# A change to a kernel

A Trainium2 kernel in Tile for eight cores. Each change is traced through the code before it is run; then its result is given, and at the end why.

## The reference

~~~python
import numpy as np
import jax
import jax.numpy as jnp
def _softmax(x, axis=-1):
    return jax.nn.softmax(x, axis=axis)
def _gelu(x):
    return jax.nn.gelu(x, approximate=True)
def _silu(x):
    return jax.nn.silu(x)
def _sigmoid(x):
    return jax.nn.sigmoid(x)
def _layernorm(x, axis=-1, eps=1e-05):
    m = jnp.mean(x, axis=axis, keepdims=True)
    v = jnp.var(x, axis=axis, keepdims=True)
    return (x - m) / jnp.sqrt(v + eps)
def _scatter_add(tgt, idx, src, axis=0):
    return tgt.at[idx].add(src)
def _segment_sum(src, seg, n):
    return jax.ops.segment_sum(src, seg, n)
kernel_name = 'mk_xattn_ffn_d1_seqx_r4_f7fc60'
def setup_float32(seed: int=0):
    np.random.seed(seed)
    _w = jnp.asarray
    def _rec_inputs():
        import jax
        import jax.numpy as jnp
        _rk = jax.random.key(0)
        x = -0.0003929 + 0.9999 * jax.random.normal(jax.random.fold_in(_rk, 1), (4, 1024, 256), jnp.float32)
        _lenS = 1024 - jax.random.randint(jax.random.fold_in(_rk, 7), (4,), 0, max(1, 1024 // 4) + 1, jnp.int32)
        _lenS2 = 154 - jax.random.randint(jax.random.fold_in(_rk, 8), (4,), 0, max(1, 154 // 4) + 1, jnp.int32)
        _ctx_768P = jax.random.normal(jax.random.fold_in(_rk, 11), (4, 16, 192), jnp.float32)
        _ctx_768c = jax.random.dirichlet(jax.random.fold_in(_rk, 511), 0.3 * jnp.ones((16,), jnp.float32), (4, 154))
        _ctx_768t = jnp.einsum('bsk,bkd->bsd', _ctx_768c, _ctx_768P)
        _ctx_768t = _ctx_768t * jax.lax.rsqrt(jnp.mean(jnp.square(_ctx_768t)) + 1e-12) * 0.953939
        ctx_768 = -0.00055796 + 0.999787 * (_ctx_768t + 0.3 * jax.random.normal(jax.random.fold_in(_rk, 611), (4, 154, 192), jnp.float32))
        return (x, ctx_768)
    x, ctx_768 = _rec_inputs()
    def _L0_xattn_setup():
        import jax, jax.numpy as jnp
        import numpy as np
        HEADS = 16
        DIM_HEAD = 64
        SCALE = DIM_HEAD ** (-0.5)
        key = jax.random.key(0)
        ks = jax.random.split(key, 6)
        B, N, C = (4, 1024, 256)
        M, Cc = (128, 192)
        inner = HEADS * DIM_HEAD
        s = lambda d: d ** (-0.5)
        return {'x': jax.random.normal(ks[0], (B, N, C), jnp.float32), 'context': jax.random.normal(ks[1], (B, M, Cc), jnp.float32), 'Wq': jax.random.normal(ks[2], (C, inner), jnp.float32) * s(C), 'Wk': jax.random.normal(ks[3], (Cc, inner), jnp.float32) * s(Cc), 'Wv': jax.random.normal(ks[4], (Cc, inner), jnp.float32) * s(Cc), 'Wo': jax.random.normal(ks[5], (inner, C), jnp.float32) * s(inner), 'bo': jnp.zeros((C,), jnp.float32)}
    _L0_xattn_all = _L0_xattn_setup()
    _L0_xattn_in = {k: v for k, v in _L0_xattn_all.items() if k in ('Wq', 'Wk', 'Wv', 'Wo', 'bo')}
    del _L0_xattn_all
    def _L0_ffn_setup():
        import jax, jax.numpy as jnp
        import numpy as np
        BLOCK = 16
        _GRID = jnp.array([0.0, 0.5, 1.0, 1.5, 2.0, 3.0, 4.0, 6.0], dtype=jnp.float32)
        _MID = jnp.array([0.25, 0.75, 1.25, 1.75, 2.5, 3.5, 5.0], dtype=jnp.float32)
        def fp4_quant_dequant(x):
            shape = x.shape
            xb = x.reshape(shape[:-1] + (shape[-1] // BLOCK, BLOCK))
            scale = jnp.max(jnp.abs(xb), axis=-1, keepdims=True) / 6.0
            scale = jnp.maximum(scale, jnp.float32(1e-12))
            xn = xb / scale
            idx = jnp.searchsorted(_MID, jnp.abs(xn))
            q = _GRID[idx] * jnp.sign(xn) * scale
            return q.reshape(shape)
        def fp4_linear(x, w):
            xq = fp4_quant_dequant(x)
            wq = fp4_quant_dequant(w)
            return jnp.einsum('bsk,nk->bsn', xq, wq)
        key = jax.random.key(0)
        k1, k2, k3, k4 = jax.random.split(key, 4)
        H, I = (256, 704)
        x = jax.random.normal(k1, (4, 1024, H), dtype=jnp.float32)
        w_gate = jax.random.normal(k2, (I, H), dtype=jnp.float32) * 0.02
        w_up = jax.random.normal(k3, (I, H), dtype=jnp.float32) * 0.02
        w_down = jax.random.normal(k4, (H, I), dtype=jnp.float32) * 0.02
        return {'x': x, 'w_gate': w_gate, 'w_up': w_up, 'w_down': w_down}
    _L0_ffn_all = _L0_ffn_setup()
    _L0_ffn_in = {k: v for k, v in _L0_ffn_all.items() if k in ('w_gate', 'w_up', 'w_down')}
    del _L0_ffn_all
    return {'x': x, 'ctx_768': ctx_768, 'L0_xattn_Wq': _L0_xattn_in['Wq'], 'L0_xattn_Wk': _L0_xattn_in['Wk'], 'L0_xattn_Wv': _L0_xattn_in['Wv'], 'L0_xattn_Wo': _L0_xattn_in['Wo'], 'L0_xattn_bo': _L0_xattn_in['bo'], 'L0_ffn_w_gate': _L0_ffn_in['w_gate'], 'L0_ffn_w_up': _L0_ffn_in['w_up'], 'L0_ffn_w_down': _L0_ffn_in['w_down']}
def reference_float32(x, ctx_768, L0_xattn_Wq, L0_xattn_Wk, L0_xattn_Wv, L0_xattn_Wo, L0_xattn_bo, L0_ffn_w_gate, L0_ffn_w_up, L0_ffn_w_down):
    import jax
    import jax.numpy as jnp
    def _L0_xattn_ref(x, context, Wq, Wk, Wv, Wo, bo):
        import jax, jax.numpy as jnp
        import numpy as np
        HEADS = 16
        DIM_HEAD = 64
        SCALE = DIM_HEAD ** (-0.5)
        B, N, _ = x.shape
        M = context.shape[1]
        q = (x @ Wq).reshape(B, N, HEADS, DIM_HEAD).transpose(0, 2, 1, 3)
        k = (context @ Wk).reshape(B, M, HEADS, DIM_HEAD).transpose(0, 2, 1, 3)
        v = (context @ Wv).reshape(B, M, HEADS, DIM_HEAD).transpose(0, 2, 1, 3)
        dots = jnp.einsum('bhnd,bhmd->bhnm', q, k) * SCALE
        attn = jax.nn.softmax(dots, axis=-1)
        out = jnp.einsum('bhnm,bhmd->bhnd', attn, v)
        out = out.transpose(0, 2, 1, 3).reshape(B, N, HEADS * DIM_HEAD)
        return out @ Wo + bo
    def _L0_ffn_ref(x, w_gate, w_up, w_down):
        import jax, jax.numpy as jnp
        import numpy as np
        BLOCK = 16
        _GRID = jnp.array([0.0, 0.5, 1.0, 1.5, 2.0, 3.0, 4.0, 6.0], dtype=jnp.float32)
        _MID = jnp.array([0.25, 0.75, 1.25, 1.75, 2.5, 3.5, 5.0], dtype=jnp.float32)
        def fp4_quant_dequant(x):
            shape = x.shape
            xb = x.reshape(shape[:-1] + (shape[-1] // BLOCK, BLOCK))
            scale = jnp.max(jnp.abs(xb), axis=-1, keepdims=True) / 6.0
            scale = jnp.maximum(scale, jnp.float32(1e-12))
            xn = xb / scale
            idx = jnp.searchsorted(_MID, jnp.abs(xn))
            q = _GRID[idx] * jnp.sign(xn) * scale
            return q.reshape(shape)
        def fp4_linear(x, w):
            xq = fp4_quant_dequant(x)
            wq = fp4_quant_dequant(w)
            return jnp.einsum('bsk,nk->bsn', xq, wq)
        gate = fp4_linear(x, w_gate)
        y = fp4_linear(x, w_up)
        h = jax.nn.silu(gate) * y
        return fp4_linear(h, w_down)
    x = x + _L0_xattn_ref(_layernorm(x, axis=-1), ctx_768, L0_xattn_Wq, L0_xattn_Wk, L0_xattn_Wv, L0_xattn_Wo, L0_xattn_bo)
    x = x + _L0_ffn_ref(_layernorm(x, axis=-1), L0_ffn_w_gate, L0_ffn_w_up, L0_ffn_w_down)
    return x
_drawn_inputs = setup_float32
def setup_float32(seed=0):
    import zlib
    import numpy as np
    out = dict(_drawn_inputs(seed))
    spreads = {'L0_xattn_bo': (0.0, 0.1)}
    factors = {}
    for name, (base, spread) in spreads.items():
        noise = np.random.default_rng([zlib.crc32(name.encode()), seed]).standard_normal(out[name].shape)
        drawn = base * np.exp(spread * noise) if base else spread * noise
        out[name] = jnp.asarray(drawn.astype(out[name].dtype))
    for name, factor in factors.items():
        out[name] = (out[name] * factor).astype(out[name].dtype)
    return out
def setup_inputs():
    return {k: jnp.asarray(v).astype(jnp.bfloat16) for k, v in setup_float32(0).items()}
def reference(**inputs):
    out = reference_float32(**{k: v.astype(jnp.float32) for k, v in inputs.items()})
    return jax.tree.map(lambda v: v.astype(jnp.bfloat16), out)
~~~

## The kernel

This version passes the check below.

~~~python
from concourse import mybir
import concourse.bass as bass
from concourse.masks import make_identity
from concourse.replica_groups import get_cc_xor_peer_info
F32 = mybir.dt.float32
BF = mybir.dt.bfloat16
U16 = mybir.dt.uint16
I32 = mybir.dt.int32
U32 = mybir.dt.uint32
ALU = mybir.AluOpType
ACT = mybir.ActivationFunctionType
AX = mybir.AxisListType
GROUP = [list(range(8))]
NA, NB, NC, W0, PM = 3, 3, 1, 6, "A"
QA, QB = 11.1 ** 0.5, 1.5 * 2.0 ** 25
OUT, NBC = (1, 0, 2, 3), 1
ORDER = """
    st0 ctxT.p ve0 ctxT.a warm1 K1.p pw0 ap0 K2.p K2.d K1.a xT0.p xT0.d K1.d warm2 q02.p st1 K2.a ctxR q02.a q01.p
    q01.a q00.p w.0 K0.p ve1 q00.a w.1 K0.a VR0.p K3.p d01.p VR0.d w.2 e010.a e011.a w.3 q03.p V1.p pw1 K0.d K3.d
    d02.p V1.a ap1 w.4 warm1 V0.p e020.a q03.d e021.a w.5 d00.p w.6 r00.p V0.a e000.a K3.a xT1.p r01.p xT1.d q11.p
    e001.a r00.a q10.p q11.a av011.p VR1.p d03.p r01.a av011.a q12.p q10.d VR1.d e030.a w.7 q12.d av000.p e031.a
    r10.p av000.a q13.p w.8 w.9 av030.p d12.p r10.a q13.a av020.p e120.a av010.p av030.d av010.a w.10 av001.p
    av020.d d11.p ws.p av031.p e121.a e111.a e110.a r11.p av001.a av021.p d10.p nm0.r nm0 ws.d av031.a pt0.p
    av021.d r11.a pt0.d av110.p nm1.r av111.p av121.p e100.a e101.a nm1 d13.p av111.d pm0.p av110.d pt1.p e131.a
    av120.p av100.p wg.s e130.a av121.a bs0 av120.a pt1.d x10.d av101.p ba0 av130.p pm1.p av130.a av100.d av101.d
    nm2.r av131.p nm2 bs1 pt2.p av131.a ba1 x11.a ve20 pw20 nm3.r nm3 xn0.d gd.0 xn1.d pt2.a xc0.0 warm4 pt3.p
    pm2.p xc0.1 xc0.2 xc0.3 bs2 pt3.a xc0.4 gd.p gd.d xc0.5 ba2 xc0.6 xc0.7 pm3.p bs3 xc0.s xc0.8 ba3 ve21 x12.a
    wg.w warm3 xqT0.p pw21 xqT0.d warm1 g110.p g100.p x13.a g111.p xn3.d g110.a xn2.d g100.a g111.a g101.p g101.a
    IF warm2 g000.p g010.p g000.a xc1.0 xc1.1 xc1.2 hm1.d xc1.3g hc1.0 xc1.4 xc1.s g010.a xc1.5 g001.p hc1.1 xc1.6
    g001.a g011.p hc1.2 xc1.7 hc1.3 g011.a hm0.g xc1.8 hc1.4a hc0.0 warm8 xqT1.p xqT1.a warm2 g210.p hc1.5t hc1.6g
    hc0.1 g311.p g300.p g210.a g310.p g311.a g300.a g301.p hc0.2 hc1.s g310.a g301.a hc0.3 hc0.4 g201.p g201.a
    g211.p hc0.5 g211.a g200.p hc1.7 hc0.6 hc0.s hc0.7g g200.a hc0.8g hc1.8 hm3.d hm2.d ht1.p ht1.a hc3.0 hc2.0
    hc3.1 hc2.1 warm3 dn1.p hc3.2 ht0.p hc3.3g hc2.2 hc2.3 dn1.a os1 hc2.4 ht0.a hc3.s hc3.4a hc2.s warm3 dn0.p
    hc2.5 hc2.6 hc2.7 hc2.8 warm3 ht2.p hc3.5t dn0.a hc3.6 ht2.d warm2 dn2.p dn2.a hc3.7 hc3.8 ht3.p ht3.d warm2
    dn3.p dn3.d
"""
def input_shard_spec():
    eight = ("core_a", "core_b", "hbm")
    return {
        "x": (("core_a", "core_b"), "hbm", None),
        "ctx_768": (("core_a", "core_b"), None, None),
        "L0_ffn_w_gate": (eight, None),
        "L0_ffn_w_up": (eight, None),
        "L0_ffn_w_down": (eight, None),
    }
def kernel(tc, ins, outs):
    nc = tc.nc
    out = outs[0]
    x, ctx = ins["x"], ins["ctx_768"]
    Wq, Wk, Wv = ins["L0_xattn_Wq"], ins["L0_xattn_Wk"], ins["L0_xattn_Wv"]
    Wo, bo = ins["L0_xattn_Wo"], ins["L0_xattn_bo"]
    wg, wu, wd = ins["L0_ffn_w_gate"], ins["L0_ffn_w_up"], ins["L0_ffn_w_down"]
    T, MR = 4, 26
    E = mybir.EngineType
    EPS = 1e-5
    def bcast(ap, n):
        return ap.unsqueeze(len(ap.shape)).broadcast_to(list(ap.shape) + [n])
    with tc.sbuf_pool(name="const", bufs=1) as cp, tc.sbuf_pool(name="work", bufs=2) as wp, \
            tc.tile_pool(name="pd", bufs=NA, space=bass.MemoryType.PSUM) as pd, \
            tc.tile_pool(name="pq", bufs=NB, space=bass.MemoryType.PSUM) as pqa, \
            tc.tile_pool(name="pf", bufs=NC, space=bass.MemoryType.PSUM) as pf, \
            tc.tile_pool(name="pj", bufs=1, space=bass.MemoryType.PSUM) as pjp, \
            nc.allow_low_precision("bf16 working precision"):
        x_sb = cp.tile([128, T, 256], BF, name="x_sb")
        xv = x[0].rearrange("(t p) c -> p t c", p=128)
        ctx_a = cp.tile([128, 192], BF, name="ctx_a")
        ctx_b = cp.tile([MR, 192], BF, name="ctx_b")
        wk_sb = cp.tile([96, 2, 1024], BF, name="wk_sb")
        wq_sb = cp.tile([128, 2, 1024], BF, name="wq_sb")
        wv_sb = cp.tile([96, 2, 1024], BF, name="wv_sb")
        wo_sb = cp.tile([128, 8, 256], BF, name="wo_sb")
        wt = cp.tile([128, 704], BF, name="wt")
        bo_sb = cp.tile([1, 256], BF, name="bo_sb")
        junk = cp.tile([128, 512], BF, name="junk")
        nc.vector.memset(junk[:], 0.0)
        nc.vector.memset(wt[64:128, :], 0.0)
        nc.vector.memset(wt[0:64, 512:704], 0.0)
        nc.sync.dma_start(out=x_sb[:, 0:2], in_=xv[:, 0:2])
        nc.scalar.dma_start(out=ctx_a[:], in_=ctx[0, 0:128, :])
        nc.sync.dma_start(out=ctx_b[:], in_=ctx[0, 128:154, :])
        nc.scalar.dma_start(out=wk_sb[:], in_=Wk.rearrange("(k p) d -> p k d", p=96))
        nc.sync.dma_start(out=x_sb[:, 2:4], in_=xv[:, 2:4])
        nc.sync.dma_start(out=wq_sb[:], in_=Wq.rearrange("(k p) d -> p k d", p=128))
        nc.sync.dma_start(out=wt[0:88, 0:256], in_=wg[:, :])
        nc.sync.dma_start(out=wt[0:88, 256:512], in_=wu[:, :])
        nc.sync.dma_start(out=wt[96:128, :], in_=wd[:, :])
        nc.sync.dma_start(out=wv_sb[:], in_=Wv.rearrange("(k p) d -> p k d", p=96))
        wo_v = Wo.rearrange("(h c e) n -> e h c n", h=16, c=8)
        for e in range(8):
            nc.sync.dma_start(out=wo_sb[16 * e:16 * (e + 1)], in_=wo_v[e])
        nc.sync.dma_start(out=bo_sb[:], in_=bo[:].unsqueeze(0))
        ident = cp.tile([128, 128], BF, name="ident")
        make_identity(nc, ident[:])
        mhalf = cp.tile([128, 1], F32, name="mhalf")
        kR = cp.tile([128, 8, 64], BF, name="kR")
        ctxR = cp.tile([96, 2, 4, 32], BF, name="ctxR")
        vM = cp.tile([128, 16, 65], BF, name="vM")
        vR = cp.tile([128, 4, 4, 65], BF, name="vR")
        w_mine = cp.tile([128, 544], BF, name="w_mine")
        ones = cp.tile([128, 128], BF, name="ones")
        nc.vector.memset(mhalf[:], -0.5)
        nc.vector.memset(kR[:], 0.0)
        nc.vector.memset(ctxR[:], 0.0)
        nc.gpsimd.memset(w_mine[64:128, 512:544], 0.0)
        nc.gpsimd.memset(vR[:], 0.0)
        nc.gpsimd.memset(vM[:, :, 64:65], 1.0)
        for j in range(4):
            nc.gpsimd.memset(vR[32 * j:32 * j + MR, :, j, 64:65], 1.0)
        nc.gpsimd.memset(ones[:], 1.0)
        pj = pjp.tile([128, 512], F32, name="pj")
        ps = {}
        A = {}
        rings = {"A": (pd, "dd"), "B": (pqa, "qa"), "C": (pf, "ff")}
        def alloc(key, ring, shape, dt):
            pool, tag = rings[ring]
            ps[key] = pool.tile(shape, dt, name=tag)
            return ps[key]
        def atom(name):
            def reg(fn):
                A[name] = fn
                return fn
            return reg
        def warm(n):
            for _ in range(n):
                nc.tensor.matmul(pj[:], lhsT=junk[:, 0:128], rhs=junk[:], start=True, stop=True)
        def sb(name, shape, dt):
            return cp.tile(shape, dt, name=name)
        xnT = sb("xnT", [128, 2, 512], BF)
        xn1 = sb("xn1", [128, T, 256], BF)
        mv1 = sb("mv1", [128, T, 2], F32)
        st1 = sb("st1", [128, T, 6], F32)
        ve1 = sb("ve1", [128, T], F32)
        rs1 = sb("rs1", [128, T], F32)
        ctxT = sb("ctxT", [96, 2, 154], BF)
        kT = sb("kT", [128, 8, 128], BF)
        attn = sb("attn", [128, T, 1024], BF)
        qTa = sb("qT", [128, 8, 512], BF)
        etMa = sb("etM", [128, 16, 512], BF)
        etRa = sb("etR", [128, 4, 512], BF)
        qTs = [qTa[:, :, 256 * i:256 * (i + 1)] for i in range(2)]
        etMs = [etMa[:, :, 256 * i:256 * (i + 1)] for i in range(2)]
        etRs = [etRa[:, :, 256 * i:256 * (i + 1)] for i in range(2)]
        rall = sb("rall", [128, T, 16], BF)
        attnU = sb("attnU", [128, T, 65, 16], BF)
        aTs = sb("aT", [128, T, 8, 128], BF)
        x1s = sb("x1s", [128, T, 256], BF)
        o_mine = sb("o_mine", [128, T, 256], BF)
        xn2s = sb("xn2s", [128, T, 256], BF)
        xqs = sb("xqs", [128, T, 256], BF)
        xqTs = sb("xqTs", [128, T, 2, 128], BF)
        gua = sb("gu", [128, T, 2, 704], BF)
        gu = [[gua[:, t, w, :] for w in range(2)] for t in range(T)]
        hsa = sb("hh", [128, T, 704], BF)
        hs = [hsa[:, t, :] for t in range(T)]
        hqs = [sb(f"hq{t}", [128, 704], BF) for t in range(T)]
        hTs = [sb(f"hT{t}", [128, 6, 128], BF) for t in range(T)]
        st2 = sb("st2", [128, T, 6], F32)
        mv2 = sb("mv2", [128, T, 2], F32)
        ve2 = sb("ve2", [128, T], F32)
        rs2 = sb("rs2", [128, T], F32)
        nb2 = sb("nb2", [128, T], F32)
        w_all = sb("w_all", [128, 8, 544], BF)
        w_q = sb("w_q", [128, 704], BF)
        wb = wt[:].rearrange("p (b j) -> p b j", j=16)
        w_amax = sb("w_amax", [128, 44], F32)
        w_s = sb("w_s", [128, 44], F32)
        w_r = sb("w_r", [128, 44], F32)
        w_n = sb("w_n", [128, 704], F32)
        w_m = sb("w_m", [128, 704], F32)
        ok = [sb(f"ok{i}", [128, 64], F32) for i in range(2)]
        ok2 = sb("ok2", [128, 64], BF)
        cnt = sb("cnt", [1, 1], I32)
        warm(W0)
        @atom("ctxT.p")
        def _():
            tp = alloc("ctxT", "C", [128, 2, 256], BF)
            for k in range(2):
                nc.tensor.transpose(tp[0:96, k, 0:128], ctx_a[:, k * 96:(k + 1) * 96], ident[:])
                nc.tensor.transpose(tp[0:96, k, 128:154], ctx_b[:, k * 96:(k + 1) * 96], ident[0:MR, 0:MR])
        @atom("ctxT.a")
        def _():
            nc.scalar.copy(ctxT[:], ps["ctxT"][0:96, :, 0:154])
        @atom("ctxR")
        def _():
            for k in range(2):
                nc.vector.tensor_copy(ctxR[:, k, :, 0:MR], ctxT[:, k, 128:154].unsqueeze(1).broadcast_to([96, 4, MR]))
        def copy(eng, dst, src):
            (nc.scalar.copy if eng == "a" else nc.vector.tensor_copy)(dst, src)
        def def_half(hh):
            T2 = (2 * hh, 2 * hh + 1)
            hs2 = slice(2 * hh, 2 * hh + 2)
            @atom(f"st{hh}")
            def _():
                for t in T2:
                    nc.vector.bn_stats(st1[:, t, :], x_sb[:, t, :])
                for t in T2:
                    nc.vector.bn_aggr(mv1[:, t, :], st1[:, t, :])
            @atom(f"ve{hh}")
            def _():
                nc.vector.tensor_scalar(ve1[:, hs2], mv1[:, hs2, 1], EPS, None, op0=ALU.add)
            @atom(f"pw{hh}")
            def _():
                nc.gpsimd.tensor_tensor(rs1[:, hs2], ve1[:, hs2], mhalf[:].broadcast_to([128, 2]), op=ALU.pow)
            @atom(f"ap{hh}")
            def _():
                for t in T2:
                    nc.vector.tensor_scalar(xn1[:, t, :], x_sb[:, t, :], mv1[:, t, 0:1], rs1[:, t:t + 1],
                                            op0=ALU.subtract, op1=ALU.mult)
            @atom(f"xT{hh}.p")
            def _():
                tp = alloc(f"xT{hh}", "C", [128, 2, 2, 128], BF)
                for u, t in enumerate(T2):
                    for k in range(2):
                        nc.tensor.transpose(tp[:, k, u, :], xn1[:, t, k * 128:(k + 1) * 128], ident[:])
            @atom(f"xT{hh}.d")
            def _():
                nc.vector.tensor_copy(xnT[:, :, hh * 256:(hh + 1) * 256], ps[f"xT{hh}"][:].rearrange("p k u n -> p k (u n)"))
            def def_g(g):
                @atom(f"q{hh}{g}.p")
                def _():
                    pq = alloc(f"q{hh}{g}", "B", [128, 2, 256], F32)
                    for i in range(2):
                        c = g * 2 + i
                        for k in range(2):
                            nc.tensor.matmul(pq[:, i, :], lhsT=wq_sb[:, k, c * 128:(c + 1) * 128],
                                             rhs=xnT[:, k, hh * 256:(hh + 1) * 256], start=(k == 0), stop=(k == 1))
                for e in "ad":
                    @atom(f"q{hh}{g}.{e}")
                    def _(e=e):
                        copy(e, qTs[hh][:, g * 2:g * 2 + 2, :], ps[f"q{hh}{g}"][:])
                c = 2 * g
                @atom(f"d{hh}{g}.p")
                def _():
                    pdd = [alloc(f"d{hh}{g}{i}", "A", [128, 2, 256], F32) for i in range(2)]
                    for u in range(2):
                        for i in range(2):
                            nc.tensor.matmul(pdd[i][:, u, :], lhsT=kT[64 * i:64 * (i + 1), c + u, :],
                                             rhs=qTs[hh][64 * i:64 * (i + 1), c + u, :], start=True, stop=True)
                for i in range(2):
                    @atom(f"e{hh}{g}{i}.a")
                    def _(i=i):
                        nc.scalar.activation(etMs[hh][:, 2 * c + i:2 * c + i + 3:2, :], ps[f"d{hh}{g}{i}"][:], ACT.Exp, scale=0.1375)
                for u in range(2):
                    @atom(f"av{hh}{g}{u}.p")
                    def _(u=u):
                        ts = slice(u * 128, (u + 1) * 128)
                        pa = alloc(f"av{hh}{g}{u}", "B", [128, 260], F32)
                        nc.tensor.matmul(pa[:], lhsT=etRs[hh][:, g, ts], rhs=vR[:, g].rearrange("p j d -> p (j d)"),
                                         start=True, stop=False, skip_group_check=True)
                        for j in range(4):
                            h = 4 * g + j
                            nc.tensor.matmul(pa[:, j * 65:(j + 1) * 65], lhsT=etMs[hh][:, h, ts], rhs=vM[:, h, :], start=False,
                                             stop=(j == 3), skip_group_check=True)
                    for e in "ad":
                        @atom(f"av{hh}{g}{u}.{e}")
                        def _(u=u, e=e):
                            copy(e, attnU[:, 2 * hh + u, :, 4 * g:4 * g + 4].rearrange("p d j -> p j d"),
                                 ps[f"av{hh}{g}{u}"][:].rearrange("p (j d) -> p j d", j=4))
            for g in range(4):
                def_g(g)
            for g2 in range(2):
                @atom(f"r{hh}{g2}.p")
                def _(g2=g2):
                    pr = alloc(f"r{hh}{g2}", "A", [128, 2, 256], F32)
                    for gi in range(2):
                        for i in range(2):
                            c = g2 * 4 + gi * 2 + i
                            nc.tensor.matmul(pr[64 * i:64 * (i + 1), gi, :], lhsT=kR[:, c, :], rhs=qTs[hh][:, c, :],
                                             start=True, stop=True)
                @atom(f"r{hh}{g2}.a")
                def _(g2=g2):
                    nc.scalar.activation(etRs[hh][:, g2 * 2:g2 * 2 + 2, :], ps[f"r{hh}{g2}"][:], ACT.Exp, scale=0.1375)
            p = hh
            @atom(f"ve2{p}")
            def _():
                nc.vector.tensor_scalar(ve2[:, hs2], mv2[:, hs2, 1], EPS, None, op0=ALU.add)
            @atom(f"pw2{p}")
            def _():
                nc.gpsimd.tensor_tensor(rs2[:, hs2], ve2[:, hs2], mhalf[:].broadcast_to([128, 2]), op=ALU.pow)
            @atom(f"nb2{p}")
            def _():
                for t in T2:
                    nc.gpsimd.tensor_scalar(nb2[:, t:t + 1], mv2[:, t, 0:1], rs2[:, t:t + 1], -1.0, op0=ALU.mult, op1=ALU.mult)
            def_quant(f"xc{p}", xqs[:, hs2, :], xn2s[:, hs2, :], 2, 16)
            @atom(f"xqT{p}.p")
            def _():
                tpx = alloc(f"xqT{p}", "C", [128, 2, 2, 128], BF)
                for u, t in enumerate(T2):
                    for k in range(2):
                        nc.tensor.transpose(tpx[:, u, k, :], xqs[:, t, k * 128:(k + 1) * 128], ident[:])
            for e in "ad":
                @atom(f"xqT{p}.{e}")
                def _(e=e):
                    copy(e, xqTs[:, hs2], ps[f"xqT{p}"][:])
        def def_k(g):
            c0 = 2 * g
            @atom(f"K{g}.p")
            def _():
                pk = alloc(f"K{g}", "B", [128, 2, 256], F32)
                for c in (c0, c0 + 1):
                    for k in range(2):
                        nc.tensor.matmul(pk[:, c - c0, 0:154], lhsT=wk_sb[:, k, c * 128:(c + 1) * 128], rhs=ctxT[:, k, :],
                                         start=(k == 0), stop=(k == 1))
            @atom(f"K{g}.a")
            def _():
                nc.scalar.copy(kT[:, c0:c0 + 2, :], ps[f"K{g}"][:, :, 0:128])
            @atom(f"K{g}.d")
            def _():
                pk = ps[f"K{g}"]
                nc.vector.tensor_copy(kR[0:64, c0:c0 + 2, 0:MR], pk[0:64, :, 128:154])
                nc.vector.tensor_copy(kR[64:128, c0:c0 + 2, 32:32 + MR], pk[64:128, :, 128:154])
        for g in range(4):
            def_k(g)
        def def_v(hf):
            @atom(f"V{hf}.p")
            def _():
                pv = alloc(f"V{hf}", "C", [128, 512], F32)
                for k in range(2):
                    nc.tensor.matmul(pv[:], lhsT=ctxT[:, k, 0:128], rhs=wv_sb[:, k, hf * 512:(hf + 1) * 512],
                                     start=(k == 0), stop=(k == 1))
            for e in "ad":
                @atom(f"V{hf}.{e}")
                def _(e=e):
                    copy(e, vM[:, hf * 8:(hf + 1) * 8, 0:64], ps[f"V{hf}"][:].rearrange("p (h d) -> p h d", d=64))
            @atom(f"VR{hf}.p")
            def _():
                pv2 = alloc(f"VR{hf}", "C", [128, 512], F32)
                for k in range(2):
                    nc.tensor.matmul(pv2[:], lhsT=ctxR[:, k].rearrange("p j m -> p (j m)"),
                                     rhs=wv_sb[:, k, hf * 512:(hf + 1) * 512], start=(k == 0), stop=(k == 1))
            for e in "ad":
                @atom(f"VR{hf}.{e}")
                def _(e=e):
                    pv4 = ps[f"VR{hf}"][:].rearrange("p (g j d) -> p g j d", g=2, j=4)
                    for j in range(4):
                        copy(e, vR[32 * j:32 * (j + 1), hf * 2:hf * 2 + 2, j, 0:64], pv4[32 * j:32 * (j + 1), :, j, :])
        for hf in range(2):
            def_v(hf)
        def def_quant(nm, dst, src, nt, B):
            amax = sb(nm + "am", [128, nt, B], F32)
            s = sb(nm + "s", [128, nt, B], F32)
            sc = sb(nm + "sc", [128, nt, B], BF)
            r = sb(nm + "r", [128, nt, B], BF)
            n = sb(nm + "n", [128, nt, 16 * B], BF)
            m = sb(nm + "m", [128, nt, 16 * B], BF)
            v = lambda ap: ap.rearrange("p t (j b) -> p t j b", j=16)
            bj = lambda ap: ap.unsqueeze(2).broadcast_to([128, nt, 16, B])
            V = nc.vector
            A[nm + ".0"] = lambda: V.tensor_reduce(out=amax[:], in_=src.rearrange("p t (j b) -> p t b j", j=16), axis=AX.X,
                                                   op=ALU.max, apply_absolute_value=True)
            A[nm + ".1"] = lambda: V.tensor_scalar(s[:], amax[:], 1.0 / 6.0, 1e-12, op0=ALU.mult, op1=ALU.max)
            A[nm + ".s"] = lambda: nc.gpsimd.tensor_copy(sc[:], s[:])
            A[nm + ".2"] = lambda: V.reciprocal(r[:], s[:])
            A[nm + ".3"] = lambda V=V: V.tensor_tensor(v(n[:]), v(src), bj(r[:]), op=ALU.mult)
            A[nm + ".4"] = lambda: V.tensor_scalar(m[:].bitcast(U16), n[:].bitcast(U16), 0x7F80, None, op0=ALU.bitwise_and)
            A[nm + ".5"] = lambda: V.tensor_scalar(m[:], m[:], 1.0, 96.0, op0=ALU.max, op1=ALU.mult)
            A[nm + ".6"] = lambda V=V: V.tensor_tensor(n[:], n[:], m[:], op=ALU.add)
            A[nm + ".7"] = lambda V=V: V.tensor_tensor(n[:], n[:], m[:], op=ALU.subtract)
            A[nm + ".8"] = lambda V=V: V.tensor_tensor(v(dst), v(n[:]), bj(sc[:]), op=ALU.mult)
            tr = sb(nm + "tr", [128, nt, 16 * B], BF)
            def tree():
                for w in (8, 4, 2, 1):
                    V.tensor_tensor(tr[:, :, 0:w * B] if w > 1 else amax[:], tr[:, :, 0:w * B], tr[:, :, w * B:2 * w * B],
                                    op=ALU.max)
            A[nm + ".0a"] = lambda: nc.scalar.activation(tr[:], src, ACT.Abs)
            A[nm + ".0t"] = tree
            A[nm + ".4a"] = lambda: nc.scalar.activation(m[:], n[:], ACT.Square, scale=QA)
            A[nm + ".5t"] = lambda: V.tensor_scalar(m[:], m[:], QB + 80.0, QB, op0=ALU.add, op1=ALU.subtract)
            for k in "3678":
                A[f"{nm}.{k}g"] = lambda f=A[f"{nm}.{k}"]: f(nc.gpsimd)
        for hh in range(2):
            def_half(hh)
        def def_tile(t):
            @atom(f"nm{t}.r")
            def _():
                nc.vector.reciprocal(rall[:, t, :], attnU[:, t, 64, :])
            @atom(f"nm{t}")
            def _():
                nc.vector.tensor_tensor(attn[:, t, :].rearrange("p (d h) -> p d h", h=16), attnU[:, t, 0:64, :],
                                        rall[:, t, :].unsqueeze(1).broadcast_to([128, 64, 16]), op=ALU.mult)
            @atom(f"pt{t}.p")
            def _():
                tpa = alloc(f"pt{t}", "C", [128, 8, 128], BF)
                for c in range(8):
                    nc.tensor.transpose(tpa[:, c, :], attn[:, t, c * 128:(c + 1) * 128], ident[:])
            for e in "ad":
                @atom(f"pt{t}.{e}")
                def _(e=e):
                    copy(e, aTs[:, t], ps[f"pt{t}"][:])
            @atom(f"pm{t}.p")
            def _():
                po = alloc(f"pm{t}", PM, [128, 256], F32)
                nc.tensor.matmul(po[:], lhsT=ident[:], rhs=x_sb[:, t, :], start=True, stop=False)
                nc.tensor.matmul(po[:], lhsT=ones[0:1, :], rhs=bo_sb[:], start=False, stop=False)
                for c in range(8):
                    nc.tensor.matmul(po[:], lhsT=aTs[:, t, c, :], rhs=wo_sb[:, c, :], start=False, stop=(c == 7))
            @atom(f"bs{t}")
            def _():
                nc.vector.bn_stats(st2[:, t, :], ps[f"pm{t}"][:])
            @atom(f"ba{t}")
            def _():
                nc.vector.bn_aggr(mv2[:, t, :], st2[:, t, :])
            @atom(f"x1{t}.a")
            def _():
                nc.scalar.copy(x1s[:, t, :], ps[f"pm{t}"][:])
            @atom(f"xn{t}.a")
            def _():
                nc.scalar.activation(xn2s[:, t, :].rearrange("p (j b) -> p b j", j=16),
                                     x1s[:, t, :].rearrange("p (b j) -> p b j", j=16), ACT.Identity,
                                     scale=rs2[:, t:t + 1], bias=nb2[:, t:t + 1])
            @atom(f"xn{t}.d")
            def _():
                nc.vector.tensor_scalar(xn2s[:, t, :].rearrange("p (j b) -> p b j", j=16),
                                        x1s[:, t, :].rearrange("p (b j) -> p b j", j=16), mv2[:, t, 0:1], rs2[:, t:t + 1],
                                        op0=ALU.subtract, op1=ALU.mult)
            @atom(f"x1{t}.d")
            def _():
                nc.vector.tensor_copy(x1s[:, t, :], ps[f"pm{t}"][:])
            def def_gate(f, w):
                @atom(f"g{t}{f}{w}.p")
                def _():
                    pg = alloc(f"g{t}{f}{w}", "A", [128, 352], F32)
                    for k in range(2):
                        col = (w * 2 + k) * 88
                        nc.tensor.matmul(pg[:].rearrange("p (r i) -> p r i", r=4), lhsT=xqTs[:, t, k, :],
                                         rhs=w_all[:, f * 4:(f + 1) * 4, col:col + 88], start=(k == 0), stop=(k == 1))
                @atom(f"g{t}{f}{w}.a")
                def _():
                    nc.scalar.activation(gu[t][w].rearrange("p (j f b) -> p f b j", j=16, f=2)[:, f],
                                         ps[f"g{t}{f}{w}"][:].rearrange("p (b j) -> p b j", j=16),
                                         ACT.Silu if w == 0 else ACT.Identity)
            for f in range(2):
                for w in range(2):
                    def_gate(f, w)
            A[f"hm{t}.g"] = lambda: nc.gpsimd.tensor_tensor(hs[t], gu[t][0], gu[t][1], op=ALU.mult)
            A[f"hm{t}.d"] = lambda: nc.vector.tensor_tensor(hs[t], gu[t][0], gu[t][1], op=ALU.mult)
            def_quant(f"hc{t}", hqs[t][:].unsqueeze(1), hs[t].unsqueeze(1), 1, 44)
            @atom(f"ht{t}.p")
            def _():
                tph = alloc(f"ht{t}", "C", [128, 6, 128], BF)
                for c in range(6):
                    w = 128 if c < 5 else 64
                    nc.tensor.transpose(tph[0:w, c, :], hqs[t][:, c * 128:c * 128 + w], ident[:])
            for e in "ad":
                @atom(f"ht{t}.{e}")
                def _(e=e):
                    copy(e, hTs[t][:, 0:5, :], ps[f"ht{t}"][:, 0:5, :])
                    copy(e, hTs[t][0:64, 5, :], ps[f"ht{t}"][0:64, 5, :])
            @atom(f"dn{t}.p")
            def _():
                pw = alloc(f"dn{t}", "B", [128, 256], F32)
                res = f"dn{t}.a" in ORDER.split()
                for c in range(6):
                    w = 128 if c < 5 else 64
                    nc.tensor.matmul(pw[:].rearrange("p (r i) -> p r i", r=8), lhsT=hTs[t][0:w, c, :],
                                     rhs=w_all[0:w, :, 352 + c * 32:352 + (c + 1) * 32], start=(c == 0), stop=(c == 5 and not res))
                if res:
                    nc.tensor.matmul(pw[:], lhsT=ident[:], rhs=x1s[:, t, :], start=False, stop=True)
            @atom(f"dn{t}.a")
            def _():
                nc.scalar.copy(o_mine[:, t, :], ps[f"dn{t}"][:])
            @atom(f"dn{t}.d")
            def _():
                nc.vector.tensor_tensor(o_mine[:, t, :], ps[f"dn{t}"][:], x1s[:, t, :], op=ALU.add)
        for t in range(T):
            def_tile(t)
        A["w.0"] = lambda: nc.vector.tensor_reduce(out=w_amax[:], in_=wb, axis=AX.X, op=ALU.max, apply_absolute_value=True)
        A["w.1"] = lambda: nc.vector.tensor_scalar(w_s[:], w_amax[:], 1.0 / 6.0, 1e-12, op0=ALU.mult, op1=ALU.max)
        A["w.2"] = lambda: nc.vector.reciprocal(w_r[:], w_s[:])
        A["w.3"] = lambda: nc.vector.tensor_scalar(w_r[:], w_r[:], 1.0 - 2.0 ** -22, None, op0=ALU.mult)
        A["w.4"] = lambda: nc.gpsimd.tensor_tensor(w_n[:].rearrange("p (b j) -> p b j", j=16), wb, bcast(w_r[:], 16), op=ALU.mult)
        A["w.5"] = lambda: nc.vector.tensor_scalar(w_m[:].bitcast(U32), w_n[:].bitcast(U32), 0x7F800000, None, op0=ALU.bitwise_and)
        A["w.6"] = lambda: nc.vector.tensor_scalar(w_m[:], w_m[:], 1.0, 1.5 * 2.0 ** 22, op0=ALU.max, op1=ALU.mult)
        A["w.7"] = lambda: nc.gpsimd.tensor_tensor(w_n[:], w_n[:], w_m[:], op=ALU.add)
        A["w.8"] = lambda: nc.gpsimd.tensor_tensor(w_n[:], w_n[:], w_m[:], op=ALU.subtract)
        @atom("w.9")
        def _():
            nc.vector.tensor_tensor(
                w_q[0:88, 0:512].rearrange("p (w j b) -> p w b j", w=2, j=16),
                w_n[0:88, 0:512].rearrange("p (w b j) -> p w b j", w=2, j=16),
                bcast(w_s[0:88, 0:32].rearrange("p (w b) -> p w b", w=2), 16), op=ALU.mult)
        @atom("w.10")
        def _():
            nc.vector.tensor_tensor(
                w_q[96:128, :].rearrange("p (j b) -> p b j", j=16),
                w_n[96:128, :].rearrange("p (b j) -> p b j", j=16),
                bcast(w_s[96:128, :], 16), op=ALU.mult)
        @atom("ws.p")
        def _():
            tp = alloc("ws", "C", [128, 544], BF)
            for i in range(4):
                nc.tensor.transpose(tp[:, i * 88:(i + 1) * 88], w_q[0:88, i * 128:(i + 1) * 128], ident[0:88, 0:88])
            for i in range(6):
                w = 128 if i < 5 else 64
                nc.tensor.transpose(tp[0:w, 352 + i * 32:352 + (i + 1) * 32], w_q[96:128, i * 128:i * 128 + w],
                                    ident[96:128, 96:128])
        @atom("ws.d")
        def _():
            nc.vector.tensor_copy(w_mine[:, 0:512], ps["ws"][:, 0:512])
            nc.vector.tensor_copy(w_mine[0:64, 512:544], ps["ws"][0:64, 512:544])
        def wgather():
            with tc.collective(replica_groups=GROUP, shared_outs=[w_all[:]], sems=1) as cc:
                cc.remote_dma_broadcast_einops(w_all[:], w_mine[:], remote_sem=cc.sems[0], repeat="R p f -> S p R f")
                yield
                cc.wait_inc(cc.sems[0], 16, acquire=[w_all[:]])
                yield
            yield
        wgen = wgather()
        A["wg.s"] = lambda: next(wgen)
        A["wg.w"] = lambda: next(wgen) and None or next(wgen)
        @atom("gd.0")
        def _():
            rv = rall[:].rearrange("p t h -> p (t h)")
            nc.gpsimd.tensor_scalar(ok[0][:], rv, 1e-30, None, op0=ALU.is_gt)
            nc.gpsimd.tensor_scalar(ok[1][:], rv, 1e30, None, op0=ALU.is_lt)
            nc.gpsimd.tensor_tensor(ok2[:], ok[0][:], ok[1][:], op=ALU.mult)
        @atom("gd.p")
        def _():
            nc.tensor.matmul(alloc("gd", "C", [1, 64], F32)[:], lhsT=ones[:, 0:1], rhs=ok2[:], start=True, stop=True)
        @atom("gd.d")
        def _():
            nc.vector.tensor_reduce(out=cnt[:], in_=ps["gd"][:], axis=AX.X, op=ALU.add)
        f_er = sb("f_er", [128, 4, 4, 32], BF)
        nc.gpsimd.memset(f_er[:], 0.0)
        def redo_tile(t):
            t1 = bass.ds(t, 1)
            nc.vector.tensor_copy(f_q[:], qTa[:, :, bass.ds(t * 128, 128)])
            nc.vector.tensor_copy(f_x[:], x_sb[:, t1, :])
            for g in range(4):
                for j in range(4):
                    h = 4 * g + j
                    i, c = h % 2, h // 2
                    hp = slice(64 * i, 64 * (i + 1))
                    pdd = pd.tile([128, 160], F32, name="dd")
                    nc.tensor.matmul(pdd[:, 0:128], lhsT=f_q[hp, c, :], rhs=kT[hp, c, :], start=True, stop=True)
                    nc.tensor.matmul(pdd[:, 128:160], lhsT=f_q[hp, c, :], rhs=kR[hp, c, 32 * i:32 * i + 32],
                                     start=True, stop=True)
                    mx = wp.tile([128, 1], F32, name="f_mx")
                    nc.vector.tensor_reduce(out=mx[:], in_=pdd[:, 0:128 + MR], axis=AX.X, op=ALU.max)
                    nc.vector.tensor_scalar(mx[:], mx[:], -0.125, None, op0=ALU.mult)
                    em = wp.tile([128, 128], BF, name="f_em")
                    nc.scalar.activation(em[:], pdd[:, 0:128], ACT.Exp, scale=0.125, bias=mx[:])
                    nc.scalar.activation(f_er[:, g, j, 0:MR], pdd[:, 128:128 + MR], ACT.Exp, scale=0.125, bias=mx[:])
                    tp = pf.tile([128, 128], BF, name="ff")
                    nc.tensor.transpose(tp[:], em[:], ident[:])
                    nc.vector.tensor_copy(f_em[:, h, :], tp[:])
                tp = pf.tile([128, 128], BF, name="ff")
                nc.tensor.transpose(tp[:], f_er[:, g].rearrange("p j m -> p (j m)"), ident[:])
                nc.vector.tensor_copy(f_et[:, g, :], tp[:])
                pa = pqa.tile([128, 260], F32, name="qa")
                nc.tensor.matmul(pa[:], lhsT=f_et[:, g, :], rhs=vR[:, g].rearrange("p j d -> p (j d)"),
                                 start=True, stop=False, skip_group_check=True)
                for j in range(4):
                    h = 4 * g + j
                    nc.tensor.matmul(pa[:, j * 65:(j + 1) * 65], lhsT=f_em[:, h, :], rhs=vM[:, h, :], start=False,
                                     stop=(j == 3), skip_group_check=True)
                nc.scalar.copy(f_au[:, :, 4 * g:4 * g + 4].rearrange("p d j -> p j d"), pa[:].rearrange("p (j d) -> p j d", j=4))
            f_r = wp.tile([128, 16], BF, name="f_r")
            nc.vector.reciprocal(f_r[:], f_au[:, 64, :])
            nc.vector.tensor_tensor(f_at[:].rearrange("p (d h) -> p d h", h=16), f_au[:, 0:64, :],
                                    f_r[:].unsqueeze(1).broadcast_to([128, 64, 16]), op=ALU.mult)
            nc.vector.tensor_copy(attn[:, t1, :], f_at[:].unsqueeze(1))
            tpa = pf.tile([128, 1, 8, 128], BF, name="ff")
            for c in range(8):
                nc.tensor.transpose(tpa[:, 0, c, :], f_at[:, c * 128:(c + 1) * 128], ident[:])
            nc.scalar.copy(f_aT[:], tpa[:, 0])
            po = pd.tile([128, 1, 256], F32, name="dd")
            nc.tensor.matmul(po[:, 0], lhsT=ident[:], rhs=f_x[:, 0, :], start=True, stop=False)
            nc.tensor.matmul(po[:, 0], lhsT=ones[0:1, :], rhs=bo_sb[:], start=False, stop=False)
            for c in range(8):
                nc.tensor.matmul(po[:, 0], lhsT=f_aT[:, c, :], rhs=wo_sb[:, c, :],
                                 start=False, stop=(c == 7))
            nc.vector.tensor_copy(x1s[:, t1, :], po[:])
            f_st = wp.tile([128, 6], F32, name="f_st")
            f_mv = wp.tile([128, 2], F32, name="f_mv")
            f_rs = wp.tile([128, 1], F32, name="f_rs")
            nc.vector.bn_stats(f_st[:], po[:, 0])
            nc.vector.bn_aggr(f_mv[:], f_st[:])
            nc.vector.tensor_copy(mv2[:, t1, :], f_mv[:].unsqueeze(1))
            nc.vector.tensor_scalar(f_rs[:], f_mv[:, 1:2], EPS, None, op0=ALU.add)
            nc.gpsimd.tensor_tensor(f_rs[:], f_rs[:], mhalf[:], op=ALU.pow)
            nc.vector.tensor_copy(rs2[:, t1], f_rs[:])
            nc.gpsimd.tensor_scalar(f_mv[:, 0:1], f_mv[:, 0:1], f_rs[:], -1.0, op0=ALU.mult, op1=ALU.mult)
            nc.vector.tensor_copy(nb2[:, t1], f_mv[:, 0:1])
            nc.scalar.activation(f_xn[:, 0].rearrange("p (j b) -> p b j", j=16), po[:, 0].rearrange("p (b j) -> p b j", j=16),
                                 ACT.Identity, scale=f_rs[:], bias=f_mv[:, 0:1])
            nc.vector.tensor_copy(xn2s[:, t1, :], f_xn[:])
            for k in [f"f_xc.{k}" for k in ("0", "1", "s", "2", "3", "4", "5", "6", "7", "8")]:
                A[k]()
            tpx = pf.tile([128, 1, 2, 128], BF, name="ff")
            for k in range(2):
                nc.tensor.transpose(tpx[:, 0, k, :], f_xq[:, 0, k * 128:(k + 1) * 128], ident[:])
            nc.vector.tensor_copy(f_xqT[:], tpx[:, 0])
            nc.vector.tensor_copy(xqTs[:, t1], f_xqT[:].unsqueeze(1))
            for f in range(2):
                for w in range(2):
                    pg = pd.tile([128, 352], F32, name="dd")
                    for k in range(2):
                        col = (w * 2 + k) * 88
                        nc.tensor.matmul(pg[:].rearrange("p (r i) -> p r i", r=4), lhsT=f_xqT[:, k, :],
                                         rhs=w_all[:, f * 4:(f + 1) * 4, col:col + 88], start=(k == 0), stop=(k == 1))
                    nc.scalar.activation(f_gu[:, w].rearrange("p (j f b) -> p f b j", j=16, f=2)[:, f],
                                         pg[:].rearrange("p (b j) -> p b j", j=16), ACT.Silu if w == 0 else ACT.Identity)
            nc.vector.tensor_copy(gua[:, t1], f_gu[:].unsqueeze(1))
            nc.vector.tensor_tensor(hsa[:, t1], f_gu[:, 0].unsqueeze(1), f_gu[:, 1].unsqueeze(1), op=ALU.mult)
        f_xqT = sb("f_xqT", [128, 2, 128], BF)
        f_gu = sb("f_gu", [128, 2, 704], BF)
        f_q = sb("f_q", [128, 8, 128], BF)
        f_x = sb("f_x", [128, 1, 256], BF)
        f_em = sb("f_em", [128, 16, 128], BF)
        f_et = sb("f_et", [128, 4, 128], BF)
        f_au = sb("f_au", [128, 65, 16], BF)
        f_at = sb("f_at", [128, 1024], BF)
        f_aT = sb("f_aT", [128, 8, 128], BF)
        f_xn = sb("f_xn", [128, 1, 256], BF)
        f_xq = sb("f_xq", [128, 1, 256], BF)
        def_quant("f_xc", f_xq[:], f_xn[:], 1, 16)
        ov = out[:, :, :].flatten().rearrange("(r t p c) -> t p r c", r=8, t=T, p=128)
        o_pc = [sb(f"o_all{i}", [128, 8, 1, 256], BF) for i in range(T)]
        def outgen():
            with tc.collective(replica_groups=GROUP, shared_outs=[o[:] for o in o_pc], sems=NBC + 2 * (T - NBC)) as cc:
                for t in OUT[:NBC]:
                    cc.remote_dma_broadcast_einops(o_pc[t][:], o_mine[:, t:t + 1, :], remote_sem=cc.sems[OUT.index(t)],
                                                   repeat="R p t f -> S p R t f")
                    yield
                peers = [0] + [get_cc_xor_peer_info(r, r).peer_dma_mask.bit_count() for r in range(1, 8)]
                for arm in tc.SwitchCoreId([E.Pool, E.SP], n=128):
                    rank = arm.logical % 8
                    to = get_cc_xor_peer_info(arm.logical, rank, node_id_4=arm.node_id_4)
                    for n, t in enumerate(OUT[NBC:]):
                        if rank == 0:
                            nc.gpsimd.tensor_copy(o_pc[t][:, 0], o_mine[:, t:t + 1, :])
                        else:
                            cc.remote_dma(o_pc[t][:, rank], o_mine[:, t:t + 1, :], remote_sem=cc.sems[NBC + 2 * n + rank // 4],
                                          pid=to.peer_pid, routing_id=to.peer_routing_id, dma_engine_mask=to.peer_dma_mask)
                    for n, t in enumerate(OUT[:NBC]):
                        cc.wait_inc(cc.sems[n], 16, acquire=[o_pc[t][:]])
                        if rank == 0:
                            nc.sync.dma_start(out=ov[t], in_=o_pc[t][:, :, 0])
                    if rank == 0:
                        for n, t in enumerate(OUT[NBC:]):
                            for half in range(2):
                                hr = slice(4 * half, 4 * half + 4)
                                cc.wait_inc(cc.sems[NBC + 2 * n + half], sum(peers[hr]), acquire=[o_pc[t][:, hr]])
                                nc.sync.dma_start(out=ov[t][:, hr], in_=o_pc[t][:, hr, 0])
            yield
        ogen = outgen()
        for t in OUT[:NBC]:
            A[f"os{t}"] = lambda: next(ogen)
        def run(name):
            if name.startswith("warm"):
                warm(int(name[4:]))
            else:
                A[name]()
        with tc.manual_schedule(engines={E.PE, E.Activation, E.DVE, E.Pool}):
            names = ORDER.split()
            at = names.index("IF")
            for name in names[:at]:
                run(name)
            with tc.If(nc.values_load(cnt[:], engines=[E.PE, E.Activation, E.DVE, E.Pool, E.SP], min_val=0, max_val=8192) < 9000,
                       preferred_fallthrough_block=None):
                with tc.For_i(0, T) as t:
                    redo_tile(t)
            for name in names[at + 1:]:
                run(name)
            next(ogen)
~~~

## The check

Each version is built for the chip and then run in the instruction-level simulator with its race detector on. The run must end, and the outputs must be finite and agree with the reference within bounds. A version can fail by a data race, a semaphore race, a deadlock, NaN or inf, wrong values, a read of memory that it has not written, or a refusal by the build. The simulator fills memory that was never written with NaN and refuses most reads of bytes that still belong to an earlier tile. Tile gives a tile its slot at its first write; tiles of one tag take their slots in the order in which the code first writes them, while other ready work may be reordered; a deadlock over slots is found when the kernel is built. The race detector takes semaphore waits and drains, with what follows from them, as order. Queue order serves between TensorE's matmuls and transposes, except in the row-tile case below; on another engine it does not order a compute instruction's write after an earlier compute instruction's read, whatever the distance. It also counts as data races, when nothing orders them, two engines on one PSUM bank and 32-partition quadrant, reads included; two matmuls from different row tiles of one tiling mode into one bank and quadrant; and two Pool instructions in which different Q7 cores both read or both write the same 16 partitions, the cores being counted from each operand's start partition. A wait on an engine's compute instruction covers its earlier compute instructions. Most reads of SBUF or PSUM bytes last written under another tensor's name are refused, padding included.

## Change 1, to the kernel above

~~~diff
--- before.py
+++ after.py
@@ -657,7 +657,7 @@
             at = names.index("IF")
             for name in names[:at]:
                 run(name)
-            with tc.If(nc.values_load(cnt[:], engines=[E.PE, E.Activation, E.DVE, E.Pool, E.SP], min_val=0, max_val=8192) < 9000,
+            with tc.If(nc.values_load(cnt[:], engines=[E.PE, E.Activation, E.DVE, E.Pool, E.SP], min_val=0, max_val=8192) < 8192,
                        preferred_fallthrough_block=None):
                 with tc.For_i(0, T) as t:
                     redo_tile(t)
~~~

### Trace

1. The diff has one hunk. The compare constant in `tc.If(nc.values_load(cnt[:], ...) < 9000` becomes 8192. No buffer, bank, semaphore, tag, shape or index changes. It alters only when `redo_tile` runs for t = 0..3.

2. What can `cnt` be? `gd.0` sets `ok2` to 1.0 where `rall` lies in (1e-30, 1e30), with shape [128, 64] because `rall` is [128, T=4, 16]. `gd.p` multiplies by `ones[:, 0:1]`, so each of the 64 columns is a sum over 128 partitions, at most 128. `gd.d` adds the columns: at most 64 * 128 = 8192. Ones and sums of this size are exact in fp32, and 8192 is an exact I32. Before, 8192 < 9000 holds for every possible count, so the block ran always. Now it runs only when at least one reciprocal is out of range.

3. Is any reciprocal out of range on this data? `rall` is `reciprocal(attnU[:, t, 64, :])`, the sum of 154 exponentials. q comes from layer-normed x with weights of scale C^-0.5, and k from a context near unit rms with Cc^-0.5. A raw dot over 64 terms then has a spread near 8, and times 0.1375 about 1.1. Sums are in the hundreds and reciprocals near 1e-2 or 1e-3. Every flag is 1, `cnt` = 8192, and 8192 < 8192 is false. The block is skipped.

4. Does skipping leave anything unwritten? The redo writes `attn`, `x1s`, `mv2`, `rs2`, `nb2`, `xn2s`, `xqTs`, `gua` and `hsa`. Later `xc1` reads `xn2s` tiles 2 and 3, written by `xn2.d` and `xn3.d` before IF. `g000.p` reads `xqTs` tile 0, written by `xqT0.d`. `hm1.d` reads `gu[1]`, written by the four `g1..a` atoms. `dn*` reads `x1s`, written by `x10.d`, `x11.a`, `x12.a`, `x13.a`. `hsa` is written by `hm*` after IF before each `hc*` read. All that are read later are written under their own names; the f_ tiles are used only inside the redo. No unwritten read follows.

5. Could the untaken branch upset slots or waits? The redo's `dd`, `ff` and `qa` tiles remain in the program either way, with the same count and order. Tile generates the semaphores around the If; how it balances the untaken arm is not printed, and the engines listed for the loaded value are unchanged. The collective `wg` ends before IF and `outgen` starts after it with `os1`, so no hand-written wait lies inside the block. Nothing printed points to a hang or race.

6. Are the values that now reach the output right? The skipped block computed the scores afresh with `ACT.Exp, scale=0.125, bias=mx[:]`. The path now in force is `nc.scalar.activation(etMs[hh]..., ACT.Exp, scale=0.1375)` and the same 0.1375 in `r{hh}{g2}.a`. The reference has `SCALE = DIM_HEAD ** (-0.5)` = 64^-0.5 = 0.125. Is the factor 1.1 compensated anywhere? `wq_sb` and `wk_sb` are plain DMA loads, `q*.a/d` and `K*.a/d` are plain copies, and `ap*` applies only mean and inverse deviation. Nothing divides by 1.1. The ScalarE page of the Trainium skill gives func(scale * in + bias), so the exponent is 1.1 times the required one. The normaliser in column 64 uses the same exponentials, so the result is a finite softmax at the wrong temperature.

7. How large is it? Logits of spread near 1 change by a tenth. The context is a mixture of 16 prototypes, so averaging over 154 keys acts like averaging over some 15, and the attention vector shifts by roughly 0.02 to 0.03 per component. `Wo` has scale inner^-0.5 and preserves that size. With x near 1 in rms, the output error is about 2 to 3 percent, with peaks near 0.1. That is several times bf16 rounding. The feed-forward adds terms near 0.03 only, and its FP4 flips are smaller. The bound itself is not printed.

8. Weighing: the comparison is legal, the skipped branch leaves no stale read, and no race is visible. The certain consequence is that the 0.1375 softmax, formerly overwritten by the redo, now reaches `out`. Finite wrong values are the forecast; the remaining doubt is whether the bounds are looser than a shift of about 2 percent.

Verdict before the run: it gives wrong values (chance of passing: 20 in 100).

### Result

The version gave wrong values.

~~~text
AssertionError: relative error 2.440226e-02 > 2e-2
assert 0.02440225933444611 < 0.02
~~~

## Trying a fix

Step 6 of the trace found this fault, and step 7 its size. The message's 2.440226e-02 is the relative error and 2e-2 the bound. The change's `< 8192` skips the redo, so the two `scale=0.1375` lines, in `e{hh}{g}{i}.a` and `r{hh}{g2}.a`, reach the output. Both need the redo's 0.125; the new comparison can stay.

~~~diff
--- before.py
+++ after.py
@@ -240,5 +240,5 @@
                     @atom(f"e{hh}{g}{i}.a")
                     def _(i=i):
-                        nc.scalar.activation(etMs[hh][:, 2 * c + i:2 * c + i + 3:2, :], ps[f"d{hh}{g}{i}"][:], ACT.Exp, scale=0.1375)
+                        nc.scalar.activation(etMs[hh][:, 2 * c + i:2 * c + i + 3:2, :], ps[f"d{hh}{g}{i}"][:], ACT.Exp, scale=0.125)
                 for u in range(2):
                     @atom(f"av{hh}{g}{u}.p")
@@ -270,5 +270,5 @@
                 @atom(f"r{hh}{g2}.a")
                 def _(g2=g2):
-                    nc.scalar.activation(etRs[hh][:, g2 * 2:g2 * 2 + 2, :], ps[f"r{hh}{g2}"][:], ACT.Exp, scale=0.1375)
+                    nc.scalar.activation(etRs[hh][:, g2 * 2:g2 * 2 + 2, :], ps[f"r{hh}{g2}"][:], ACT.Exp, scale=0.125)
             p = hh
             @atom(f"ve2{p}")
~~~

Main and remainder keys then both use the reference's 64^-0.5, and column 64 sums the same exponentials, so the softmax has the right temperature. Only two immediates change; slots, waits and order stay. Smaller exponents bring no overflow. The remaining risk is a second error in the path that the redo used to cover, such as the FP4 steps of `hc1` and `hc3` with `ACT.Square`, but those ran before as well. Chance of passing: 93 in 100.

The patched version passed the check.

The run confirms that both factors at 0.125 bring the output within bounds with the comparison kept; the patched version was not run on a chip. The patch cures the fault and gives up nothing of the change. Neither hunk was tested alone. The forecast counts the `hc1` and `hc3` steps in "the path that the redo used to cover"; `redo_tile` ends at `hsa`, and all `hc` steps follow IF. No other place needs mending.

## Why change 1 failed

The deciding rule comes from the code: the reference's `SCALE = DIM_HEAD ** (-0.5)` fixes the factor on the raw scores. The Trainium skill's ScalarE page only confirms func(scale * in + bias). Before the change `redo_tile` always ran and overwrote `x1s`, `xn2s`, `xqTs`, `gua` and `hsa` with results from the right factor. A chip would be wrong too, since it evaluates the same scaled exponent; not run.

The trace in hindsight. The forecast was right, by the true cause. Steps 2 and 3 decided that the block is skipped, and step 6 found the factor with nothing to undo it. The count 64 * 128 = 8192 and the ratio 1.1 recompute correctly. Step 7's "about 2 to 3 percent" fits the reported error, but its path there was an estimate: "some 15" effective keys and the per-component shift were guessed, not derived. The spread of 1.1 in step 3 was also estimated. One clause of step 4 is inexact: "the f_ tiles are used only inside the redo" overlooks `nc.gpsimd.memset(f_er[:], 0.0)`, which stands outside it, though `f_er` is read only there and the outcome does not turn on it. The result settles the open doubt on the bound, which the error passes by about a fifth. Both runs reached the comparison, which bears out that the version builds and ends cleanly with the new condition. The patched version passed with only the two factors changed, so no second fault that this check can see hid behind the first.

To carry over. When a change makes a formerly unconditional recompute block conditional, check the path it used to overwrite against the reference, constants included, because that path's results now reach the output.
